# Four-layer GNN kernel in raw Bass: edge direction and metadata of the first layer's sums, placement of the reverse records, and PSUM hand-offs between PE, DVE and ACT

A Trainium2 kernel in raw Bass, reviewed for correctness before it was run.

## The reference

~~~python
import numpy as np
import jax
import jax.numpy as jnp
def _softmax(x, axis=-1):
    return jax.nn.softmax(x, axis=axis)
def _gelu(x):
    return jax.nn.gelu(x, approximate=True)
def _silu(x):
    return jax.nn.silu(x)
def _sigmoid(x):
    return jax.nn.sigmoid(x)
def _layernorm(x, axis=-1, eps=1e-05):
    m = jnp.mean(x, axis=axis, keepdims=True)
    v = jnp.var(x, axis=axis, keepdims=True)
    return (x - m) / jnp.sqrt(v + eps)
def _scatter_add(tgt, idx, src, axis=0):
    return tgt.at[idx].add(src)
def _segment_sum(src, seg, n):
    return jax.ops.segment_sum(src, seg, n)
kernel_name = 'mk_gnn_resnorm_d4_gnn_r32_810305'
def setup_inputs(seed: int=0):
    np.random.seed(seed)
    _w = jnp.asarray
    def _rec_inputs():
        import jax
        import jax.numpy as jnp
        _gk = jax.random.key(seed)
        x = -0.000202 + 1 * jax.random.normal(jax.random.fold_in(_gk, 1), (3125, 64), jnp.float32)
        src = jax.random.randint(jax.random.fold_in(_gk, 2), (50000,), 0, 3125, jnp.int32)
        dst = jnp.minimum((3125 * jax.random.uniform(jax.random.fold_in(_gk, 3), (50000,)) ** 2.0).astype(jnp.int32), 99999)
        _o = jnp.argsort(dst, stable=True)
        src = src[_o]
        dst = dst[_o]
        edge_attr_64 = -9.77346e-05 + 0.999888 * jax.random.normal(jax.random.fold_in(_gk, 12), (50000, 64), jnp.float32)
        edge_type_8 = jax.random.randint(jax.random.fold_in(_gk, 14), (50000,), 0, 8, jnp.int32)
        edge_weight = jax.random.uniform(jax.random.fold_in(_gk, 15), (50000,), jnp.float32, 0.0, 0.0625)
        return (x, src, dst, edge_attr_64, edge_type_8, edge_weight)
    x, src, dst, edge_attr_64, edge_type_8, edge_weight = _rec_inputs()
    def _L0_gnn_setup():
        import jax, jax.numpy as jnp
        import numpy as np
        N = 3125
        E = 50000
        NEG_SLOPE = 0.01
        def spmm(rows, cols, vals, x):
            msgs = x[cols] * vals[:, None]
            return jax.ops.segment_sum(msgs, rows, num_segments=N)
        def tag_layer(x, rows, cols, vals, W, b, k, activation):
            fstack = [x]
            for _ in range(k):
                fstack.append(spmm(rows, cols, vals, fstack[-1]))
            h = jnp.concatenate(fstack, axis=-1)
            h = h @ W.T + b
            if activation:
                h = jnp.where(h >= 0, h, NEG_SLOPE * h)
            return h
        key = jax.random.key(seed)
        ks = jax.random.split(key, 10)
        feats = [64, 128, 128, 64]
        k_hops = 2
        inp = {'x': jax.random.normal(ks[0], (N, feats[0]), dtype=jnp.float32), 'rows': jax.random.randint(ks[1], (E,), 0, N, dtype=jnp.int32), 'cols': jax.random.randint(ks[2], (E,), 0, N, dtype=jnp.int32), 'vals': jax.random.uniform(ks[3], (E,), dtype=jnp.float32) / 16.0}
        for i, (fin, fout) in enumerate(zip(feats[:-1], feats[1:]), start=1):
            din = fin * (k_hops + 1)
            w = jax.random.normal(ks[3 + i], (fout, din), dtype=jnp.float32) * np.float32(np.sqrt(2.0 / (din + fout)))
            inp[f'W{i}'] = w
            inp[f'b{i}'] = jnp.zeros((fout,), dtype=jnp.float32)
        return inp
    _L0_gnn_all = _L0_gnn_setup()
    _L0_gnn_in = {k: v for k, v in _L0_gnn_all.items() if k in ('W1', 'b1', 'W2', 'b2', 'W3', 'b3')}
    del _L0_gnn_all
    def _L1_gnn_setup():
        import jax, jax.numpy as jnp
        import numpy as np
        N_NODES = 50000
        N_EDGES = 50000
        D = 64
        R = 8
        def _rgcn_layer(x, edge_index, edge_type, W, root, bias):
            src, dst = (edge_index[0], edge_index[1])
            h = jnp.einsum('nd,rdf->rnf', x, W)
            msg = h[edge_type, src]
            agg = jax.ops.segment_sum(msg, dst, num_segments=x.shape[0])
            return agg + x @ root + bias
        key = jax.random.key(seed)
        ks = jax.random.split(key, 9)
        adj = jax.random.randint(ks[0], (2, N_EDGES), 0, N_NODES, dtype=jnp.int32)
        features = jax.random.normal(ks[1], (N_NODES, D), dtype=jnp.float32)
        edge_type = jax.random.randint(ks[2], (N_EDGES,), 0, R, dtype=jnp.int32)
        s = 1.0 / np.sqrt(D)
        W1 = jax.random.normal(ks[3], (R, D, D), dtype=jnp.float32) * s
        root1 = jax.random.normal(ks[4], (D, D), dtype=jnp.float32) * s
        b1 = jnp.zeros((D,), dtype=jnp.float32)
        W2 = jax.random.normal(ks[5], (R, D, D), dtype=jnp.float32) * s
        root2 = jax.random.normal(ks[6], (D, D), dtype=jnp.float32) * s
        b2 = jnp.zeros((D,), dtype=jnp.float32)
        return {'adj': adj, 'features': features, 'edge_type': edge_type, 'W1': W1, 'root1': root1, 'b1': b1, 'W2': W2, 'root2': root2, 'b2': b2}
    _L1_gnn_all = _L1_gnn_setup()
    _L1_gnn_in = {k: v for k, v in _L1_gnn_all.items() if k in ('W1', 'root1', 'b1', 'W2', 'root2', 'b2')}
    del _L1_gnn_all
    def _L2_gnn_setup():
        import jax, jax.numpy as jnp
        import numpy as np
        NUM_NODES = 3125
        NUM_HYPEREDGES = 6250
        NNZ = 37500
        IN_DIM = 64
        HID_DIM = 64
        OUT_DIM = 64
        def _hypergraph_conv(x, node_idx, edge_idx, D_inv, B_inv, W, b):
            xt = x @ W
            e = B_inv[:, None] * jax.ops.segment_sum(xt[node_idx], edge_idx, num_segments=NUM_HYPEREDGES)
            out = D_inv[:, None] * jax.ops.segment_sum(e[edge_idx], node_idx, num_segments=NUM_NODES)
            return out + b
        key = jax.random.key(seed)
        k1, k2, k3, k4, k5, k6, k7, k8 = jax.random.split(key, 8)
        x = jax.random.normal(k1, (NUM_NODES, IN_DIM), dtype=jnp.float32)
        node_idx = jax.random.randint(k2, (NNZ,), 0, NUM_NODES, dtype=jnp.int64)
        edge_idx = jax.random.randint(k3, (NNZ,), 0, NUM_HYPEREDGES, dtype=jnp.int64)
        hyperedge_index = jnp.stack([node_idx, edge_idx], axis=0)
        s1 = 1.0 / np.sqrt(IN_DIM)
        s2 = 1.0 / np.sqrt(HID_DIM)
        W1 = jax.random.uniform(k4, (IN_DIM, HID_DIM), jnp.float32, -s1, s1)
        b1 = jax.random.uniform(k5, (HID_DIM,), jnp.float32, -s1, s1)
        W2 = jax.random.uniform(k6, (HID_DIM, OUT_DIM), jnp.float32, -s2, s2)
        b2 = jax.random.uniform(k7, (OUT_DIM,), jnp.float32, -s2, s2)
        return {'x': x, 'hyperedge_index': hyperedge_index, 'W1': W1, 'b1': b1, 'W2': W2, 'b2': b2}
    _L2_gnn_all = _L2_gnn_setup()
    _L2_gnn_in = {k: v for k, v in _L2_gnn_all.items() if k in ('W1', 'b1', 'W2', 'b2')}
    del _L2_gnn_all
    def _L3_gnn_setup():
        import jax, jax.numpy as jnp
        import numpy as np
        N_NODES = 50000
        N_EDGES = 25000
        HID = 64
        def _mpnn_layer(h, efeat, src, dst, W_msg, b_msg, W_app, b_app, residual=True):
            h_src = h[src]
            m = jax.nn.relu(jnp.concatenate([h_src, efeat], axis=-1) @ W_msg + b_msg)
            agg = jax.ops.segment_sum(m, dst, num_segments=h.shape[0])
            h_new = jax.nn.relu(jnp.concatenate([h, agg], axis=-1) @ W_app + b_app)
            if residual:
                h_new = h_new + h
            return h_new
        key = jax.random.key(seed)
        ks = jax.random.split(key, 14)
        s = 1.0 / np.sqrt(2 * HID)
        inp = {'feat': jax.random.normal(ks[0], (N_NODES, HID), jnp.float32), 'efeat': jax.random.normal(ks[1], (N_EDGES, HID), jnp.float32), 'src': jax.random.randint(ks[2], (N_EDGES,), 0, N_NODES, jnp.int32), 'dst': jax.random.randint(ks[3], (N_EDGES,), 0, N_NODES, jnp.int32), 'W1_msg': jax.random.uniform(ks[4], (2 * HID, HID), jnp.float32, -s, s), 'b1_msg': jnp.zeros((HID,), jnp.float32), 'W1_app': jax.random.uniform(ks[5], (2 * HID, HID), jnp.float32, -s, s), 'b1_app': jnp.zeros((HID,), jnp.float32), 'W2_msg': jax.random.uniform(ks[6], (2 * HID, HID), jnp.float32, -s, s), 'b2_msg': jnp.zeros((HID,), jnp.float32), 'W2_app': jax.random.uniform(ks[7], (2 * HID, HID), jnp.float32, -s, s), 'b2_app': jnp.zeros((HID,), jnp.float32)}
        return inp
    _L3_gnn_all = _L3_gnn_setup()
    _L3_gnn_in = {k: v for k, v in _L3_gnn_all.items() if k in ('W1_msg', 'b1_msg', 'W1_app', 'b1_app', 'W2_msg', 'b2_msg', 'W2_app', 'b2_app')}
    del _L3_gnn_all
    return {'x': x, 'src': src, 'dst': dst, 'edge_attr_64': edge_attr_64, 'edge_type_8': edge_type_8, 'edge_weight': edge_weight, 'L0_gnn_W1': _L0_gnn_in['W1'], 'L0_gnn_b1': _L0_gnn_in['b1'], 'L0_gnn_W2': _L0_gnn_in['W2'], 'L0_gnn_b2': _L0_gnn_in['b2'], 'L0_gnn_W3': _L0_gnn_in['W3'], 'L0_gnn_b3': _L0_gnn_in['b3'], 'L1_gnn_W1': _L1_gnn_in['W1'], 'L1_gnn_root1': _L1_gnn_in['root1'], 'L1_gnn_b1': _L1_gnn_in['b1'], 'L1_gnn_W2': _L1_gnn_in['W2'], 'L1_gnn_root2': _L1_gnn_in['root2'], 'L1_gnn_b2': _L1_gnn_in['b2'], 'L2_gnn_W1': _L2_gnn_in['W1'], 'L2_gnn_b1': _L2_gnn_in['b1'], 'L2_gnn_W2': _L2_gnn_in['W2'], 'L2_gnn_b2': _L2_gnn_in['b2'], 'L3_gnn_W1_msg': _L3_gnn_in['W1_msg'], 'L3_gnn_b1_msg': _L3_gnn_in['b1_msg'], 'L3_gnn_W1_app': _L3_gnn_in['W1_app'], 'L3_gnn_b1_app': _L3_gnn_in['b1_app'], 'L3_gnn_W2_msg': _L3_gnn_in['W2_msg'], 'L3_gnn_b2_msg': _L3_gnn_in['b2_msg'], 'L3_gnn_W2_app': _L3_gnn_in['W2_app'], 'L3_gnn_b2_app': _L3_gnn_in['b2_app']}
def reference(x, src, dst, edge_attr_64, edge_type_8, edge_weight, L0_gnn_W1, L0_gnn_b1, L0_gnn_W2, L0_gnn_b2, L0_gnn_W3, L0_gnn_b3, L1_gnn_W1, L1_gnn_root1, L1_gnn_b1, L1_gnn_W2, L1_gnn_root2, L1_gnn_b2, L2_gnn_W1, L2_gnn_b1, L2_gnn_W2, L2_gnn_b2, L3_gnn_W1_msg, L3_gnn_b1_msg, L3_gnn_W1_app, L3_gnn_b1_app, L3_gnn_W2_msg, L3_gnn_b2_msg, L3_gnn_W2_app, L3_gnn_b2_app):
    import jax
    import jax.numpy as jnp
    def _L0_gnn_ref(x, rows, cols, vals, W1, b1, W2, b2, W3, b3):
        import jax, jax.numpy as jnp
        import numpy as np
        N = 3125
        E = 50000
        NEG_SLOPE = 0.01
        def spmm(rows, cols, vals, x):
            msgs = x[cols] * vals[:, None]
            return jax.ops.segment_sum(msgs, rows, num_segments=N)
        def tag_layer(x, rows, cols, vals, W, b, k, activation):
            fstack = [x]
            for _ in range(k):
                fstack.append(spmm(rows, cols, vals, fstack[-1]))
            h = jnp.concatenate(fstack, axis=-1)
            h = h @ W.T + b
            if activation:
                h = jnp.where(h >= 0, h, NEG_SLOPE * h)
            return h
        k = 2
        h = tag_layer(x, rows, cols, vals, W1, b1, k, activation=True)
        h = tag_layer(h, rows, cols, vals, W2, b2, k, activation=True)
        h = tag_layer(h, rows, cols, vals, W3, b3, k, activation=False)
        return h
    def _L1_gnn_ref(adj, features, edge_type, W1, root1, b1, W2, root2, b2):
        import jax, jax.numpy as jnp
        import numpy as np
        N_NODES = 50000
        N_EDGES = 50000
        D = 64
        R = 8
        def _rgcn_layer(x, edge_index, edge_type, W, root, bias):
            src, dst = (edge_index[0], edge_index[1])
            h = jnp.einsum('nd,rdf->rnf', x, W)
            msg = h[edge_type, src]
            agg = jax.ops.segment_sum(msg, dst, num_segments=x.shape[0])
            return agg + x @ root + bias
        x = _rgcn_layer(features, adj, edge_type, W1, root1, b1)
        x = jax.nn.relu(x)
        x = _rgcn_layer(x, adj, edge_type, W2, root2, b2)
        return x
    def _L2_gnn_ref(x, hyperedge_index, W1, b1, W2, b2):
        import jax, jax.numpy as jnp
        import numpy as np
        NUM_NODES = 3125
        NUM_HYPEREDGES = 6250
        NNZ = 37500
        IN_DIM = 64
        HID_DIM = 64
        OUT_DIM = 64
        def _hypergraph_conv(x, node_idx, edge_idx, D_inv, B_inv, W, b):
            xt = x @ W
            e = B_inv[:, None] * jax.ops.segment_sum(xt[node_idx], edge_idx, num_segments=NUM_HYPEREDGES)
            out = D_inv[:, None] * jax.ops.segment_sum(e[edge_idx], node_idx, num_segments=NUM_NODES)
            return out + b
        node_idx = hyperedge_index[0]
        edge_idx = hyperedge_index[1]
        ones = jnp.ones((node_idx.shape[0],), dtype=x.dtype)
        D = jax.ops.segment_sum(ones, node_idx, num_segments=NUM_NODES)
        B = jax.ops.segment_sum(ones, edge_idx, num_segments=NUM_HYPEREDGES)
        D_inv = jnp.where(D > 0, 1.0 / D, 0.0)
        B_inv = jnp.where(B > 0, 1.0 / B, 0.0)
        h = jax.nn.relu(_hypergraph_conv(x, node_idx, edge_idx, D_inv, B_inv, W1, b1))
        y = _hypergraph_conv(h, node_idx, edge_idx, D_inv, B_inv, W2, b2)
        return y
    def _L3_gnn_ref(feat, efeat, src, dst, W1_msg, b1_msg, W1_app, b1_app, W2_msg, b2_msg, W2_app, b2_app):
        import jax, jax.numpy as jnp
        import numpy as np
        N_NODES = 50000
        N_EDGES = 25000
        HID = 64
        def _mpnn_layer(h, efeat, src, dst, W_msg, b_msg, W_app, b_app, residual=True):
            h_src = h[src]
            m = jax.nn.relu(jnp.concatenate([h_src, efeat], axis=-1) @ W_msg + b_msg)
            agg = jax.ops.segment_sum(m, dst, num_segments=h.shape[0])
            h_new = jax.nn.relu(jnp.concatenate([h, agg], axis=-1) @ W_app + b_app)
            if residual:
                h_new = h_new + h
            return h_new
        h1 = _mpnn_layer(feat, efeat, src, dst, W1_msg, b1_msg, W1_app, b1_app)
        h2 = _mpnn_layer(h1, efeat, src, dst, W2_msg, b2_msg, W2_app, b2_app)
        return h2
    edge_index = jnp.stack([src, dst])
    x = _layernorm(x + _L0_gnn_ref(x, src, dst, edge_weight, L0_gnn_W1, L0_gnn_b1, L0_gnn_W2, L0_gnn_b2, L0_gnn_W3, L0_gnn_b3), axis=-1)
    x = _layernorm(x + _L1_gnn_ref(edge_index, x, edge_type_8, L1_gnn_W1, L1_gnn_root1, L1_gnn_b1, L1_gnn_W2, L1_gnn_root2, L1_gnn_b2), axis=-1)
    x = _layernorm(x + _L2_gnn_ref(x, edge_index, L2_gnn_W1, L2_gnn_b1, L2_gnn_W2, L2_gnn_b2), axis=-1)
    x = _layernorm(x + _L3_gnn_ref(x, edge_attr_64, src, dst, L3_gnn_W1_msg, L3_gnn_b1_msg, L3_gnn_W1_app, L3_gnn_b1_app, L3_gnn_W2_msg, L3_gnn_b2_msg, L3_gnn_W2_app, L3_gnn_b2_app), axis=-1)
    return x
_drawn_inputs = setup_inputs
def setup_inputs(seed=0):
    import zlib
    import numpy as np
    out = dict(_drawn_inputs(seed))
    spreads = {'L0_gnn_b1': (0.0, 0.1),
     'L0_gnn_b2': (0.0, 0.1),
     'L0_gnn_b3': (0.0, 0.1),
     'L1_gnn_b1': (0.0, 0.373),
     'L1_gnn_b2': (0.0, 0.766),
     'L3_gnn_b1_msg': (0.0, 0.1),
     'L3_gnn_b1_app': (0.0, 0.1),
     'L3_gnn_b2_msg': (0.0, 0.1),
     'L3_gnn_b2_app': (0.0, 0.317)}
    factors = {'edge_weight': 3.706}
    for name, (base, spread) in spreads.items():
        noise = np.random.default_rng([zlib.crc32(name.encode()), seed]).standard_normal(out[name].shape)
        drawn = base * np.exp(spread * noise) if base else spread * noise
        out[name] = jnp.asarray(drawn.astype(out[name].dtype))
    for name, factor in factors.items():
        out[name] = (out[name] * factor).astype(out[name].dtype)
    return out
~~~

## The kernel before

This version failed with a data race:

~~~text
PsumBankConflict: PSUM bank conflict (core 0): DVE READ(ps) and the earlier PE WRITE(ps) both use PSUM bank 1, partitions 0-31, and nothing orders them: the earlier instruction is PE instruction #6 and engine DVE is only synchronized with PE instructions through #4. Two engines may not access one 2048-byte PSUM bank within the same 32-partition quadrant at the same time, reads included and whether or not their bytes overlap (here partitions 0-127 on PE and 0-127 on DVE): the bank is one single-ported RAM per partition and the hardware does not arbitrate. On trn2 the NEFF runs to completion and NRT reports TRAINIUM_NC_ERROR_TYPE_PSUM_COLLISION (NRT_EXEC_COMPLETED_WITH_ERR, code 1004), a colliding read can return corrupted data and a colliding Activation or DVE write is mostly dropped; measured for every pairing of a PE write, an Activation read or write and a DVE read or write in one block, clean across quadrants and across banks. Order the two with a semaphore wait, or put them on different banks. (neuron-cc's scheduler fences such pairs, in a pass concourse does not run; Tile serializes the accesses to each PSUM bank.)
Prior Instruction I-2275 :  PE Matmult out=[dt.float32@ps_set+512:[[4096, 128], [1, 512]]] in=[dt.bfloat16@zeros_set:[[512, 128], [1, 512]], dt.bfloat16@zeros_set:[[512, 128], [1, 128]]] start_tensor_calc=True stop_tensor_calc=False tile_size=(128, 128) tile_position=(0, 0) 
[cut]
~~~

Parts that the change does not touch are left out, as marked.

~~~python
from contextlib import ExitStack
import concourse.bass as bass
from concourse import mybir
FP32 = mybir.dt.float32
BF16 = mybir.dt.bfloat16
I32 = mybir.dt.int32
ALU = mybir.AluOpType
ACT = mybir.ActivationFunctionType
AX = mybir.AxisListType
P = 128
NODES = 3125
EDGES = 50000
F = 64
HID = 128
TYPES = 8
LN_EPS = 1e-5
SLOPE = 0.01
NB = -(-NODES // P)
FULLB = NODES // P
LASTN = NODES - FULLB * P
ROWS = NB * P
COLS = EDGES // P
TAIL = EDGES - COLS * P
EC = COLS + 1
SENT = NB * P
GRP = 8
RING = 4
TILES = -(-((EDGES + NB * (P - 1)) // P + 1) // (GRP * RING)) * GRP * RING
ITERS = TILES // (GRP * RING)
GPP = TILES // GRP
SLOTS = TILES * P
META = 4
REC = META + F
SCOL = 15
SSTEPS = COLS // (2 * SCOL)
assert SSTEPS * 2 * SCOL == COLS
MCH = 8
MT = TILES // MCH
BANK = 512
NG = 5
GB = NB // NG
assert NG * GB == NB
PASSES = (
    [dict(d=F, w=True)] * 2 + [dict(d=HID, w=True)] * 2 + [dict(d=F, w=True)] * 2
    + [dict(d=F, typed=True)] * 2
    + [dict(d=F, count=True), dict(d=F, count=True, rev=True), dict(d=F), dict(d=F, rev=True)]
    + [dict(d=F, attr=True)] * 2
)
NPASS = len(PASSES)
PROJ = {
    "tag1": dict(k=[HID, F], d=HID, d2=0),
    "tag2": dict(k=[HID, HID, HID], d=HID, d2=0),
    "tag3": dict(k=[HID], d=3 * F, d2=0),
    "rgcn1": dict(k=[F], d=TYPES * F, d2=F),
    "rgcn2": dict(k=[F], d=TYPES * F, d2=F),
    "hyper1": dict(k=[F], d=F, d2=0),
    "hyper2": dict(k=[F], d=F, d2=0),
    "mpnn1": dict(k=[F], d=F, d2=F),
    "app1": dict(k=[F], d=F, d2=0),
    "mpnn2": dict(k=[F], d=F, d2=F),
    "app2": dict(k=[F], d=F, d2=0),
}
_tr = 0
for _i, _p in enumerate(PROJ.values()):
    _p["index"] = _i
    _p["tr0"] = _tr
    _tr += NG * len(_p["k"])
def gnn_kernel(nc, a, out):
    ctx = ExitStack()
    with ctx:
        def sb(name, shape, dt=FP32):
            return ctx.enter_context(nc.sbuf_tensor(name, shape, dt))
        def sem(name):
            return ctx.enter_context(nc.semaphore(name))
        def dram(name, shape, dt=FP32):
            return nc.dram_tensor(name, shape, dt, kind="Internal").ap()
        records = dram("records", (SLOTS, REC))
        records_rev = dram("records_rev", (SLOTS, 2))
        tables = [dram(f"table{n}", (ROWS * (TYPES if q.get("typed") else 1), q["d"]))
                  for n, q in enumerate(PASSES)]
        iota_i = sb("iota_i", [P, P], I32)
        iota_f = sb("iota_f", [P, P])
        part_i = sb("part_i", [P, 1], I32)
        part_f = sb("part_f", [P, 1])
        ident = sb("ident", [P, P])
        below = sb("below", [P, P])
        ones = sb("ones", [P, P])
        zeros = sb("zeros", [P, BANK], BF16)
        tile0_i = sb("tile0_i", [1, TILES], I32)
        tile0_f = sb("tile0_f", [1, TILES])
        src_i = sb("src_i", [P, EC], I32)
        dst_i = sb("dst_i", [P, EC], I32)
        typ_i = sb("typ_i", [P, EC], I32)
        ew = sb("ew", [P, EC])
        slot_i = [sb(f"slot_i{k}", [P, EC], I32) for k in range(2)]
        sel_ring = sb("sel_ring", [P, RING, GRP, P])
        msg_ring = sb("msg_ring", [P, RING, GRP * HID])
        work = sel_ring[:, :, :, :].rearrange("p s g c -> p (s g c)")[:, 0:10 * EC].rearrange("p (n c) -> p n c", n=10)
        blk_f = [work[:, k, :] for k in (0, 1)]
        loc_f = [work[:, k, :] for k in (2, 3)]
        row_f = [work[:, k, :] for k in (4, 5)]
        typed_f = work[:, 6, :]
        blk_i, low_i, tmp_a = (work[:, k, :].bitcast(I32) for k in (7, 8, 9))
        rec_ring = msg_ring[:, :, :].rearrange("p s c -> p (s c)")[:, 0:2 * SCOL * REC]\
            .rearrange("p (h c r) -> p h c r", h=2, c=SCOL)
        recr_ring = sb("recr_ring", [P, 2, SCOL, 2])
        slot_ring = sb("slot_ring", [P, 2, SCOL], I32)
        tot = sb("tot", [P, NB + 1])
        base = sb("base", [P, NB + 1])
        padded_i = sb("padded_i", [P, NB + 1], I32)
        padded_f = sb("padded_f", [P, NB + 1])
        start = [sb(f"start{k}", [P, NB + 1]) for k in range(2)]
        tblk = sb("tblk", [1, TILES])
        blk64 = [sb(f"blk64_{k}", [1, TILES], I32) for k in range(2)]
        blk128 = sb("blk128", [1, TILES], I32)
        row_src = sb("row_src", [P, TILES], I32)
        row_typed = sb("row_typed", [P, TILES], I32)
        row_dst = sb("row_dst", [P, TILES], I32)
        loc_dst = sb("loc_dst", [P, TILES])
        loc_src = sb("loc_src", [P, TILES])
        weight = sb("weight", [P, TILES])
        rev_meta = sb("rev_meta", [P, TILES, 2])
        idx_ring = sb("idx_ring", [P, RING, GRP], I32)
        area = sb("area", [P, 16900])
        eq = area[:, 0:(NB + 1) * EC // 2 + 1].bitcast(BF16)[:, 0:(NB + 1) * EC]\
            .rearrange("p (b c) -> p b c", b=NB + 1)
        o = 5200
        cum = area[:, o:o + (NB + 1) * EC].rearrange("p (b c) -> p b c", b=NB + 1)
        chunk = [area[:, k * MT * REC:(k + 1) * MT * REC].rearrange("p (t r) -> p t r", r=REC)
                 for k in range(2)]
        wide = area[:, 0:NB * TYPES * F].rearrange("p (b d) -> p b d", b=NB)
        attr_ring = area[:, 12800:12800 + RING * GRP * F].rearrange("p (s g f) -> p s g f", s=RING, g=GRP)
        relu_ring = area[:, 14848:14848 + RING * GRP * F].rearrange("p (s g) -> p s g", s=RING)
        attrT = area[0:F, 0:GRP * P]
        def nodes(name, d):
            return sb(name, [P, NB, d])
        x = nodes("x", F)
        xf = nodes("xf", HID)
        agg = nodes("agg", HID)
        h1 = area[:, 0:NB * HID].rearrange("p (b d) -> p b d", b=NB)
        hop = area[:, NB * HID:2 * NB * HID].rearrange("p (b d) -> p b d", b=NB)
        part = area[:, 2 * NB * HID:3 * NB * HID].rearrange("p (b d) -> p b d", b=NB)
        t64 = nodes("t64", F)
        r64 = nodes("r64", F)
        h64 = nodes("h64", F)
        xT = sb("xT", [P, 3, GB * P])
        mean = sb("mean", [P, NB])
        var = sb("var", [P, NB])
        std = sb("std", [P, NB])
# ... lines 150 to 152 left out
        inv = [sb(f"inv{k}", [P, NB]) for k in range(2)]
        w_tag1a = sb("w_tag1a", [HID, HID])
        w_tag1b = sb("w_tag1b", [F, HID])
        w_tag2 = sb("w_tag2", [HID, 3, HID])
        w_tag3 = sb("w_tag3", [HID, 3, F])
# ... lines 158 to 171 left out
        ps = ctx.enter_context(nc.psum_tensor("ps", [P, 8 * BANK], FP32))
# ... lines 173 to 178 left out
        x_in = sem("x_in")
        weights_in = sem("weights_in")
        pool_steps = sem("pool_steps")
        pe_steps = sem("pe_steps")
        iota_made = sem("iota_made")
        consts_made = sem("consts_made")
        fill_made = sem("fill_made")
        filled = sem("filled")
        dve_step = sem("dve_step")
        totals_made = sem("totals_made")
        totals_summed = sem("totals_summed")
        ranked = sem("ranked")
        rec_made = sem("rec_made")
        attr_in = [sem(f"attr_in{k}") for k in range(2)]
        scattered = [sem(f"scattered{k}") for k in range(2)]
        chunk_in = [sem(f"chunk_in{k}") for k in range(2)]
        chunk_used = sem("chunk_used")
        rev_in = sem("rev_in")
        meta_made = sem("meta_made")
        table_stored = sem("table_stored")
        table_made = sem("table_made")
        acc_zeroed = sem("acc_zeroed")
        idx_ready = sem("idx_ready")
        gathered = [sem(f"gathered{k}") for k in range(RING)]
        sel_ready = sem("sel_ready")
        summed = sem("summed")
        acc_done = sem("acc_done")
        acc_saved = sem("acc_saved")
        acc_copied = sem("acc_copied")
        att_loaded = [sem(f"att_loaded{k}") for k in range(RING)]
        att_turned = sem("att_turned")
        att_ready = sem("att_ready")
        att_projected = sem("att_projected")
        att_added = sem("att_added")
        att_relu = sem("att_relu")
        proj_in = sem("proj_in")
        turned = sem("turned")
# ... lines 216 to 225 left out
        FILLED = 16 * 2 * -(-TILES // (2 * SCOL))
        N_EDGE_LOADS, N_WEIGHTS = 8, 32
        block = ctx.enter_context(nc.Block())
        @block.sync
        def _(sp):
# ... lines 231 to 237 left out
            for c in range(0, TILES, 2 * SCOL):
                n = min(2 * SCOL, TILES - c)
                sp.dma_start(table[:, c:c + n, :],
                             rec_ring[:, :, :, :].rearrange("p h c r -> p (h c) r")[:, 0:n, :]).then_inc(filled, 16)
            table = records_rev.rearrange("(p t) r -> p t r", p=P)
            for c in range(0, TILES, 2 * SCOL):
                n = min(2 * SCOL, TILES - c)
                sp.dma_start(table[:, c:c + n, :],
                             recr_ring[:, :, :, :].rearrange("p h c r -> p (h c) r")[:, 0:n, :]).then_inc(filled, 16)
            sp.dma_start(x[:, 0:FULLB, :], a["x"][0:FULLB * P, :].rearrange("(b p) f -> p b f", p=P)).then_inc(x_in, 16)
            sp.dma_start(x[0:LASTN, FULLB, :], a["x"][FULLB * P:NODES, :]).then_inc(x_in, 16)
# ... lines 249 to 269 left out
            def load_attr(i, h, first=False):
                if first:
                    sp.wait_ge(filled, FILLED)
                else:
                    sp.wait_ge(scattered[h], 16 * SCOL * i)
                sp.dma_start(rec_ring[:, h, :, META:REC],
                             attr[:, bass.ds(i * 2 * SCOL + h * SCOL, SCOL), :]).then_inc(attr_in[h], 16)
            for h in range(2):
                load_attr(0, h, first=True)
            with sp.Fori(1, SSTEPS) as i:
                for h in range(2):
                    load_attr(i, h)
            sp.wait_ge(scattered[0], 16 * SCOL * SSTEPS)
            sp.dma_start(rec_ring[0:TAIL, 0, 0, META:REC], a["edge_attr"][COLS * P:EDGES, :]).then_inc(attr_in[0], 16)
            sp.wait_ge(table_made, 1)
            sp.dma_start(tables[0].rearrange("(p b) d -> p (b d)", p=P),
                         x[:, :, :].rearrange("p b d -> p (b d)")).then_inc(table_stored, 16)
            sp.wait_ge(scattered[0], 16 * (SCOL * SSTEPS + 1))
            sp.wait_ge(scattered[1], 16 * SCOL * SSTEPS)
            sp.wait_ge(ranked, 2)
            table = records.rearrange("(p t) r -> p t r", p=P)
            for c in range(MCH):
                if c >= 2:
                    sp.wait_ge(chunk_used, c - 1)
                sp.dma_start(chunk[c % 2], table[:, c * MT:(c + 1) * MT, :]).then_inc(chunk_in[c % 2], 16)
            sp.wait_ge(scattered[0], 16 * (2 * SCOL * SSTEPS + 2))
            sp.wait_ge(scattered[1], 16 * 2 * SCOL * SSTEPS)
            sp.dma_start(rev_meta[:, :, :].rearrange("p t r -> p (t r)"),
                         records_rev.rearrange("(p t) r -> p (t r)", p=P)).then_inc(rev_in, 16)
            staged = {2: h1, 3: hop, 6: wide, 7: wide}
            for n in range(NPASS):
# ... lines 301 to 319 left out
        def _(pool):
            nc.gpsimd.iota(iota_i[:, :], pattern=[[1, P]], base=0, channel_multiplier=0).then_inc(iota_made, 1)
            nc.gpsimd.iota(part_i[:, :], pattern=[[0, 1]], base=0, channel_multiplier=1).then_inc(iota_made, 1)
            nc.gpsimd.iota(tile0_i[:, :], pattern=[[P, TILES]], base=0, channel_multiplier=0).then_inc(iota_made, 1)
            def put(table, rec, h, j, n=P):
                nc.gpsimd.indirect_dma_start(
                    out=table, out_offset=bass.IndirectOffsetOnAxis(ap=slot_ring[:, h, j:j + 1], axis=0),
                    in_=rec[:, h, j, :], in_offset=None).then_inc(scattered[h], 16)
            pool.wait_ge(filled, FILLED)
            with pool.Fori(0, SSTEPS) as i:
# ... lines 330 to 338 left out
            with pool.Fori(0, SSTEPS) as i:
                for h in range(2):
                    pool.wait_ge(rec_made, i * 2 + (2 * SSTEPS + 1 + h + 1))
                    pool.sem_inc(pool_steps, 1)
                    for j in range(SCOL):
                        put(records_rev, recr_ring, h, j)
            pool.wait_ge(rec_made, 4 * SSTEPS + 2)
            put(records_rev, recr_ring, 0, 0)
            for n, q in enumerate(PASSES):
                pool.wait_ge(table_stored, 16 * (n + 1))
                g0 = GPP * n
                with pool.Fori(0, ITERS) as i:
                    for s in range(RING):
                        pool.wait_ge(idx_ready, i * RING + (g0 + s + 1))
                        pool.sem_inc(pool_steps, 1)
                        for j in range(GRP):
                            nc.gpsimd.indirect_dma_start(
                                out=msg_ring[:, s, j * q["d"]:(j + 1) * q["d"]], out_offset=None, in_=tables[n],
                                in_offset=bass.IndirectOffsetOnAxis(ap=idx_ring[:, s, j:j + 1], axis=0),
                            ).then_inc(gathered[s], 16)
        @block.tensor
        def _(pe):
            for k in range(2):
                pe.wait_ge(totals_made, k + 1)
                nc.tensor.matmul(ps[:, 0:NB + 1], below[:, :], tot[:, :], start=True, stop=True)
                nc.tensor.matmul(ps[:, BANK:BANK + NB + 1], ones[:, :], tot[:, :], start=True, stop=True)\
                    .then_inc(totals_summed, 1)
            pe.wait_ge(consts_made, 1)
            pe.wait_ge(weights_in, 16 * (N_WEIGHTS - 3))
            def zero_acc(n):
                q = PASSES[n]
                banks = 8 if q.get("count") else -(-NB * q["d"] // BANK)
                for k in range(banks):
                    last = nc.tensor.matmul(ps[:, k * BANK:(k + 1) * BANK], zeros[:, 0:P], zeros[:, :],
                                            start=True, stop=False, skip_group_check=True)
                last.then_inc(acc_zeroed, 1)
                if n == 0:
                    nc.tensor.matmul(ps[:, 0:1], zeros[:, 0:P], zeros[:, 0:1],
                                     start=False, stop=False, skip_group_check=True).then_inc(summed, RING)
            def sum_group(n, i, s):
                q = PASSES[n]
                d = q["d"]
                offsets = (blk128 if d == HID else blk64[1 if q.get("rev") else 0])
                _, at = nc.values_load_multi_w_load_instructions(
                    offsets[0:1, bass.ds(i * (RING * GRP) + s * GRP, GRP)], engines=[mybir.EngineType.PE],
                    min_val=0, max_val=(NB - 1) * d, skip_runtime_bounds_check_because="blocks are 0..24")
                if q.get("attr"):
                    l0 = GPP * (n - (NPASS - 2))
                    pe.wait_ge(att_relu, i * RING + (l0 + s + 1))
                else:
                    pe.wait_ge(gathered[s], i * (16 * GRP) + 16 * GRP * (ITERS * n + 1))
                pe.wait_ge(sel_ready, i * RING + (GPP * n + s + 1))
                for j in range(GRP):
                    rhs = (relu_ring if q.get("attr") else msg_ring)[:, s, j * d:(j + 1) * d]
# ... lines 393 to 398 left out
            def turn_attr(l, i, s, first=False):
                n = NPASS - 2 + l
                pe.wait_ge(att_loaded[s], i * 16 + 16 * (ITERS * l + 1))
                if not first:
                    pe.wait_ge(att_ready, i * RING + (GPP * l + s))
                pe.sem_inc(pe_steps, 1)
                for j in range(GRP):
                    last = nc.tensor.transpose(ps[0:F, ATT0 + j * P:ATT0 + (j + 1) * P], attr_ring[:, s, j, :], ident[:, :])
                last.then_inc(att_turned, 1)
            def project_attr(l, i, s, first=False):
                pe.wait_ge(att_ready, i * RING + (GPP * l + s + 1))
                if not first:
                    pe.wait_ge(att_added, i * RING + (GPP * l + s))
                m0 = MSG0 + BANK * (s % 2)
                for j in range(GRP):
# ... lines 414 to 416 left out
            def run_pass(n):
                q = PASSES[n]
                if n:
                    pe.wait_ge(acc_saved, n)
                if n == 1:
                    pe.wait_ge(acc_copied, 1)
                zero_acc(n)
                if q.get("attr"):
# ... lines 425 to 443 left out
                nc.tensor.matmul(ps[:, 0:1], zeros[:, 0:P], zeros[:, 0:1],
                                 start=False, stop=False, skip_group_check=True).then_inc(acc_done, 1)
            def project(name, inputs, weights, bias=None, weights2=None, bias2=None):
                q = PROJ[name]
                d = q["d"]
                pitch = 256 if d == 3 * F else d
                for g in range(NG):
                    m = q["index"] * NG + g
                    for k, (of, kd) in enumerate(zip(inputs, q["k"])):
                        t = q["tr0"] + g * len(q["k"]) + k
                        if g == 0 and k == 0:
                            pe.wait_ge(proj_in, q["index"] + 1)
                        if t:
                            pe.wait_ge(turned_sb, t)
                        for b in range(GB):
                            last = nc.tensor.transpose(ps[0:kd, TR0 + b * P:TR0 + (b + 1) * P],
                                                       of[:, g * GB + b, 0:kd], ident[:, :])
                        last.then_inc(turned, 1)
                    pe.wait_ge(turned_sb, q["tr0"] + (g + 1) * len(q["k"]))
                    if m:
                        pe.wait_ge(product_out, m)
                    for b in range(GB):
                        for c0, w, bi, dd in ((b * pitch, weights, bias, d), (SECOND0 + b * F, weights2, bias2, F)):
# ... lines 467 to 480 left out
            project("tag1", [xf, agg], [w_tag1a[:, :], w_tag1b[:, :]], b_tag1[:, :])
            pe.wait_ge(product_out, NG * 1)
            run_pass(2)
            run_pass(3)
            project("tag2", [h1, hop, agg], [w_tag2[:, k, :] for k in range(3)], b_tag2[:, :])
            project("tag3", [xf], [flat(w_tag3)], b_tag3[:, :])
            pe.wait_ge(product_out, NG * 3)
            run_pass(4)
            run_pass(5)
            project("rgcn1", [x], [flat(w_rel[0])], None, [w_root[0][:, :]], b_root[0][:, :])
            pe.wait_ge(product_out, NG * 4)
            run_pass(6)
            project("rgcn2", [h64], [flat(w_rel[1])], None, [w_root[1][:, :]], b_root[1][:, :])
            pe.wait_ge(product_out, NG * 5)
            run_pass(7)
            project("hyper1", [x], [w_hyp[0][:, :]])
            pe.wait_ge(product_out, NG * 6)
            run_pass(8)
            run_pass(9)
            project("hyper2", [h64], [w_hyp[1][:, :]])
            pe.wait_ge(product_out, NG * 7)
            run_pass(10)
            run_pass(11)
            project("mpnn1", [x], [w_msgh[0][:, :]], b_msg[0][:, :], [w_apph[0][:, :]], b_app[0][:, :])
            pe.wait_ge(product_out, NG * 8)
            run_pass(12)
            project("app1", [agg], [w_appa[0][:, :]])
            project("mpnn2", [h64], [w_msgh[1][:, :]], b_msg[1][:, :], [w_apph[1][:, :]], b_app[1][:, :])
            pe.wait_ge(product_out, NG * 10)
            run_pass(13)
            project("app2", [agg], [w_appa[1][:, :]])
        @block.scalar
        def _(act):
            def make_records(key, i, h, waited, n=SCOL):
                c = bass.ds(i * (2 * SCOL) + h * SCOL, n)
                if waited is not None:
                    act.wait_ge(scattered[h], waited)
                if key == 0:
                    nc.scalar.copy(rec_ring[:, h, 0:n, 0], row_f[1][:, c])
                    nc.scalar.copy(rec_ring[:, h, 0:n, 1], loc_f[0][:, c])
                    nc.scalar.copy(rec_ring[:, h, 0:n, 2], ew[:, c])
                    nc.scalar.copy(rec_ring[:, h, 0:n, 3], typed_f[:, c])
                else:
                    nc.scalar.copy(recr_ring[:, h, 0:n, 0], row_f[0][:, c])
                    nc.scalar.copy(recr_ring[:, h, 0:n, 1], loc_f[1][:, c])
                nc.scalar.copy(slot_ring[:, h, 0:n], slot_i[key][:, c]).then_inc(rec_made, 1)
            act.wait_ge(ranked, 1)
            act.wait_ge(filled, FILLED)
            for h in range(2):
                make_records(0, 0, h, None)
            with act.Fori(1, SSTEPS) as i:
                for h in range(2):
                    make_records(0, i, h, i * (16 * SCOL))
            make_records(0, SSTEPS, 0, 16 * SCOL * SSTEPS, n=1)
            act.wait_ge(ranked, 2)
            used = [16 * (SCOL * SSTEPS + 1), 16 * SCOL * SSTEPS]
            with act.Fori(0, SSTEPS) as i:
                for h in range(2):
                    make_records(1, i, h, i * (16 * SCOL) + used[h])
            make_records(1, SSTEPS, 0, 16 * (2 * SCOL * SSTEPS + 1), n=1)
            def turn_out(name):
                q = PROJ[name]
                for g in range(NG):
                    for k, kd in enumerate(q["k"]):
                        t = q["tr0"] + g * len(q["k"]) + k
                        m = q["index"] * NG + g
                        act.wait_ge(turned, t + 1)
                        if m:
                            act.wait_ge(product, m)
                        nc.scalar.copy(xT[0:kd, k, :], ps[0:kd, TR0:TR0 + GB * P]).then_inc(turned_sb, 1)
            def make_std(n):
                act.wait_ge(var_made, n)
                nc.scalar.activation(std[:, :], var[:, :], ACT.Sqrt).then_inc(std_made, 1)
            def attr_out(l, i, s, first=False):
                act.wait_ge(att_turned, i * RING + (GPP * l + s + 1))
                if not first:
                    act.wait_ge(att_projected, i * RING + (GPP * l + s))
                nc.scalar.copy(attrT, ps[0:F, ATT0:ATT0 + GRP * P]).then_inc(att_ready, 1)
            def attr_pass(l):
                attr_out(l, 0, 0, first=(l == 0))
                def steps(i, last=False):
                    for s in range(RING):
                        act.wait_ge(att_added, i * RING + (GPP * l + s + 2))
                        nc.scalar.activation(relu_ring[:, s, :], relu_ring[:, s, :], ACT.Relu).then_inc(att_relu, 1)
                        if not (last and s == RING - 1):
                            ni, ns = (i, s + 1) if s + 1 < RING else (i + 1, 0)
                            attr_out(l, ni, ns)
                with act.Fori(0, ITERS - 1) as i:
                    steps(i)
                steps(ITERS - 1, last=True)
            act.wait_ge(acc_done, 1)
            nc.scalar.copy(xf[:, :, F:HID], ps[:, 0:NB * F].rearrange("p (b d) -> p b d", d=F)).then_inc(acc_copied, 1)
            turn_out("tag1")
            turn_out("tag2")
            turn_out("tag3")
            make_std(1)
            turn_out("rgcn1")
            turn_out("rgcn2")
            make_std(2)
            turn_out("hyper1")
            turn_out("hyper2")
            make_std(3)
            turn_out("mpnn1")
            attr_pass(0)
            turn_out("app1")
            turn_out("mpnn2")
            attr_pass(1)
            turn_out("app2")
            make_std(4)
        @block.vector
        def _(dve):
# ... lines 592 to 599 left out
            v.memset(typ_i[:, COLS:EC], 0).then_inc(fill_made, 1)
            v.memset(ew[:, COLS:EC], 0.0).then_inc(fill_made, 1)
            v.memset(x[:, FULLB, :], 0.0).then_inc(fill_made, 1)
            step(v.memset(rec_ring[:, :, :, :], 0.0))
            step(v.memset(recr_ring[:, :, :, :], 0.0))
            v.memset(rec_ring[:, :, :, 1], -1.0).then_inc(fill_made, 1)
            v.memset(recr_ring[:, :, :, 1], -1.0).then_inc(fill_made, 1)
            v.memset(b_tag3[:, F:3 * F], 0.0)
            v.memset(ones[:, :], 1.0)
# ... lines 609 to 613 left out
            v.tensor_scalar(ident[:, :], iota_f[:, :], part_f[:, 0:1], None, ALU.is_equal)
            v.tensor_scalar(below[:, :], iota_f[:, :], part_f[:, 0:1], None, ALU.is_gt).then_inc(consts_made, 1)
            dve.wait_ge(edges_in, 16 * N_EDGE_LOADS)
            for k, key in ((0, dst_i), (1, src_i)):
# ... lines 618 to 624 left out
            for k in range(2):
                with dve.Fori(0, NB + 1) as b:
                    v.tensor_scalar(eq[:, bass.ds(b, 1), :].rearrange("p a c -> p (a c)"), blk_f[k][:, :],
                                    iota_f[:, bass.ds(b, 1)], None, ALU.is_equal).then_inc(dve_step, 1)
                    dve.wait_ge(dve_step, b + (done[0] + 1))
                    row = eq[:, bass.ds(b, 1), :].rearrange("p a c -> p (a c)")
# ... lines 631 to 635 left out
                dve.wait_ge(totals_summed, k + 1)
                step(v.tensor_scalar(padded_i[:, :], ps[:, BANK:BANK + NB + 1], float(P - 1), None, ALU.add))
                step(v.tensor_scalar(padded_i[:, :], padded_i[:, :], 7, 7, ALU.logical_shift_right,
                                     ALU.logical_shift_left))
# ... lines 640 to 642 left out
                step(v.scalar_tensor_tensor(base[:, :], ps[:, 0:NB + 1], -1.0, start[k][:, :], ALU.add, ALU.add))
                with dve.Fori(0, NB + 1) as b:
                    c = cum[:, bass.ds(b, 1), :].rearrange("p a c -> p (a c)")
                    v.scalar_tensor_tensor(c, c, base[:, bass.ds(b, 1)],
                                           eq[:, bass.ds(b, 1), :].rearrange("p a c -> p (a c)"),
                                           ALU.add, ALU.mult)
                dve.drain()
                step(v.tensor_reduce(blk_f[k][:, :], cum.rearrange("p b c -> p c b"), AX.X, ALU.add))
                step(v.tensor_copy(slot_i[k][:, :], blk_f[k][:, :]))
                v.tensor_scalar(low_i[:, :], slot_i[k][:, :], P - 1, None, ALU.bitwise_and)
                step(v.tensor_scalar(blk_i[:, :], slot_i[k][:, :], 7, None, ALU.logical_shift_right))
                v.scalar_tensor_tensor(slot_i[k][:, :], low_i[:, :], float(TILES), blk_i[:, :], ALU.mult, ALU.add)\
                    .then_inc(ranked, 1)
                step(v.memset(tblk[:, :], 0.0))
                for b in range(1, NB):
                    step(v.scalar_tensor_tensor(tblk[:, :], tile0_f[:, :], start[k][0:1, b:b + 1], tblk[:, :],
                                                ALU.is_ge, ALU.add))
                step(v.tensor_scalar(blk64[k][:, :], tblk[:, :], float(F), None, ALU.mult))
                if k == 0:
                    v.tensor_scalar(blk128[:, :], tblk[:, :], float(HID), None, ALU.mult)
            dve.wait_ge(x_in, 32)
            step(v.tensor_copy(xf[:, :, 0:F], x[:, :, :]))
            v.engine_nop().then_inc(table_made, 1)
            for c in range(MCH):
                dve.wait_ge(chunk_in[c % 2], 16 * (c // 2 + 1))
                t = slice(c * MT, (c + 1) * MT)
                v.tensor_copy(row_src[:, t], chunk[c % 2][:, :, 0])
                v.tensor_copy(loc_dst[:, t], chunk[c % 2][:, :, 1])
                v.tensor_copy(weight[:, t], chunk[c % 2][:, :, 2])
                v.tensor_copy(row_typed[:, t], chunk[c % 2][:, :, 3]).then_inc(chunk_used, 1)
            dve.wait_ge(rev_in, 16)
            v.tensor_copy(row_dst[:, :], rev_meta[:, :, 0])
            step(v.tensor_copy(loc_src[:, :], rev_meta[:, :, 1]))
            def prepare(n, i, s):
                q = PASSES[n]
                g = GPP * n + s
                c0 = i * (RING * GRP) + s * GRP
                dve.wait_ge(summed, i * RING + (g + 1))
                v.tensor_copy(idx_ring[:, s, :], index_of(q)[:, bass.ds(c0, GRP)]).then_inc(idx_ready, 1)
                place = loc_src if q.get("rev") else loc_dst
                for j in range(GRP):
                    c = bass.ds(c0 + j, 1)
                    if q.get("w"):
                        last = v.tensor_scalar(sel_ring[:, s, j, :], iota_f[:, :], place[:, c], weight[:, c],
                                               ALU.is_equal, ALU.mult)
                    else:
                        last = v.tensor_scalar(sel_ring[:, s, j, :], iota_f[:, :], place[:, c], None, ALU.is_equal)
                last.then_inc(sel_ready, 1)
            def run_pass(n):
                if PASSES[n].get("attr"):
                    l = n - (NPASS - 2)
# ... lines 694 to 708 left out
                else:
                    with dve.Fori(0, ITERS) as i:
                        for s in range(RING):
                            prepare(n, i, s)
                dve.wait_ge(acc_done, n + 1)
            def sums(n):
                d = PASSES[n]["d"]
# ... lines 716 to 728 left out
            def layernorm(z, n):
# ... lines 730 to 733 left out
                step(v.tensor_reduce(var[:, :], x[:, :, :], AX.X, ALU.add))
                v.tensor_scalar(var[:, :], var[:, :], 1.0 / F, LN_EPS, ALU.mult, ALU.add).then_inc(var_made, 1)
                dve.wait_ge(std_made, n)
                step(v.reciprocal(rstd[:, :], std[:, :]))
# ... lines 738 to 740 left out
            def leaky(to):
# ... lines 742 to 744 left out
                return post
            def copy_to(to, to2=None):
                def post(b, first, second):
                    if to2 is not None:
# ... lines 749 to 758 left out
            run_pass(0)
            v.tensor_copy(t64[:, :, :], sums(0)).then_inc(acc_saved, 1)
            signal(table_made)
            run_pass(1)
            dve.wait_ge(acc_copied, 1)
            v.tensor_copy(agg[:, :, 0:F], sums(1)).then_inc(acc_saved, 1)
            signal(proj_in)
            drain_products("tag1", leaky(h1))
            signal(table_made)
            run_pass(2)
            v.tensor_copy(hop, sums(2)).then_inc(acc_saved, 1)
            signal(table_made)
            run_pass(3)
            v.tensor_copy(agg[:, :, :], sums(3)).then_inc(acc_saved, 1)
            signal(proj_in)
            drain_products("tag2", leaky(xf))
# ... lines 775 to 780 left out
            run_pass(4)
            v.tensor_tensor(t64[:, :, :], sums(4), part[:, :, F:2 * F], ALU.add).then_inc(acc_saved, 1)
            signal(table_made)
            run_pass(5)
            v.tensor_tensor(h64[:, :, :], sums(5), part[:, :, 0:F], ALU.add).then_inc(acc_saved, 1)
            dve.wait_ge(acc_saved, 6)
            step(v.tensor_tensor(h64[:, :, :], h64[:, :, :], x[:, :, :], ALU.add))
            layernorm(h64[:, :, :], 1)
# ... lines 789 to 791 left out
            run_pass(6)
            v.tensor_tensor(h64[:, :, :], sums(6), r64[:, :, :], ALU.add).then_inc(acc_saved, 1)
            dve.wait_ge(acc_saved, 7)
            step(v.tensor_scalar(h64[:, :, :], h64[:, :, :], 0.0, None, ALU.max))
            signal(proj_in)
            drain_products("rgcn2", copy_to(wide, r64))
            signal(table_made)
            run_pass(7)
            v.tensor_tensor(h64[:, :, :], sums(7), r64[:, :, :], ALU.add).then_inc(acc_saved, 1)
            dve.wait_ge(acc_saved, 8)
            step(v.tensor_tensor(h64[:, :, :], h64[:, :, :], x[:, :, :], ALU.add))
            layernorm(h64[:, :, :], 2)
# ... lines 804 to 806 left out
            for k in range(2):
                n = 8 + 2 * k
                run_pass(n)
                if k == 0:
                    inverse_degree(0)
                v.tensor_tensor(t64[:, :, :], sums(n), wide_of(inv[0][:, :]), ALU.mult).then_inc(acc_saved, 1)
                signal(table_made)
                run_pass(n + 1)
                if k == 0:
                    inverse_degree(1)
                v.tensor_tensor(h64[:, :, :], sums(n + 1), wide_of(inv[1][:, :]), ALU.mult).then_inc(acc_saved, 1)
                dve.wait_ge(acc_saved, n + 2)
                bias = b_hyp[k][:, :].unsqueeze(1).to_broadcast([P, NB, F])
                step(v.tensor_tensor(h64[:, :, :], h64[:, :, :], bias, ALU.add))
# ... lines 821 to 835 left out
            run_pass(12)
            v.tensor_copy(agg[:, :, 0:F], sums(12)).then_inc(acc_saved, 1)
            signal(proj_in)
            drain_products("app1", applied(x, h64))
# ... lines 840 to 842 left out
            run_pass(13)
            v.tensor_copy(agg[:, :, 0:F], sums(13)).then_inc(acc_saved, 1)
            signal(proj_in)
            drain_products("app2", applied(h64, h64))
# ... lines 847 to 850 left out
def kernel(**inputs):
# ... lines 852 to 876 left out
    for name, v in arrays.items():
        feeds["in_" + name] = v
        aps[name] = nc.dram_tensor("in_" + name, v.shape, mybir.dt.from_np(v.dtype), kind="ExternalInput").ap()
    out = nc.dram_tensor("out_0", (NODES, F), FP32, kind="ExternalOutput").ap()
# ... lines 881 to 884 left out
~~~

## The change

The TAG layer gathers `x[dst]` and sums by `src`, so its six passes now run on the src-sorted order. The edge weight moves into the reverse records (`RMETA = 4`), the forward records shrink to three metadata columns, and `blk128` is taken from the src-sorted blocks. The reverse metadata now lies in the shared `area` buffer. PE waits for `blocks_made` before it zeroes the accumulators, and ACT takes its copy of the first hop only after DVE has saved its own, so no two engines are in one PSUM bank together.

~~~diff
--- before.py
+++ after.py
@@ -28,9 +28,10 @@
 TILES = -(-((EDGES + NB * (P - 1)) // P + 1) // (GRP * RING)) * GRP * RING
 ITERS = TILES // (GRP * RING)
 GPP = TILES // GRP
 SLOTS = TILES * P
-META = 4
+META = 3
+RMETA = 4
 REC = META + F
 SCOL = 15
 SSTEPS = COLS // (2 * SCOL)
 assert SSTEPS * 2 * SCOL == COLS
@@ -40,9 +41,9 @@
 NG = 5
 GB = NB // NG
 assert NG * GB == NB
 PASSES = (
-    [dict(d=F, w=True)] * 2 + [dict(d=HID, w=True)] * 2 + [dict(d=F, w=True)] * 2
+    [dict(d=F, w=True, rev=True)] * 2 + [dict(d=HID, w=True, rev=True)] * 2 + [dict(d=F, w=True, rev=True)] * 2
     + [dict(d=F, typed=True)] * 2
     + [dict(d=F, count=True), dict(d=F, count=True, rev=True), dict(d=F), dict(d=F, rev=True)]
     + [dict(d=F, attr=True)] * 2
 )
@@ -74,9 +75,9 @@
             return ctx.enter_context(nc.semaphore(name))
         def dram(name, shape, dt=FP32):
             return nc.dram_tensor(name, shape, dt, kind="Internal").ap()
         records = dram("records", (SLOTS, REC))
-        records_rev = dram("records_rev", (SLOTS, 2))
+        records_rev = dram("records_rev", (SLOTS, RMETA))
         tables = [dram(f"table{n}", (ROWS * (TYPES if q.get("typed") else 1), q["d"]))
                   for n, q in enumerate(PASSES)]
         iota_i = sb("iota_i", [P, P], I32)
         iota_f = sb("iota_f", [P, P])
@@ -102,9 +103,9 @@
         typed_f = work[:, 6, :]
         blk_i, low_i, tmp_a = (work[:, k, :].bitcast(I32) for k in (7, 8, 9))
         rec_ring = msg_ring[:, :, :].rearrange("p s c -> p (s c)")[:, 0:2 * SCOL * REC]\
             .rearrange("p (h c r) -> p h c r", h=2, c=SCOL)
-        recr_ring = sb("recr_ring", [P, 2, SCOL, 2])
+        recr_ring = sb("recr_ring", [P, 2, SCOL, RMETA])
         slot_ring = sb("slot_ring", [P, 2, SCOL], I32)
         tot = sb("tot", [P, NB + 1])
         base = sb("base", [P, NB + 1])
         padded_i = sb("padded_i", [P, NB + 1], I32)
@@ -118,17 +119,17 @@
         row_dst = sb("row_dst", [P, TILES], I32)
         loc_dst = sb("loc_dst", [P, TILES])
         loc_src = sb("loc_src", [P, TILES])
         weight = sb("weight", [P, TILES])
-        rev_meta = sb("rev_meta", [P, TILES, 2])
         idx_ring = sb("idx_ring", [P, RING, GRP], I32)
         area = sb("area", [P, 16900])
         eq = area[:, 0:(NB + 1) * EC // 2 + 1].bitcast(BF16)[:, 0:(NB + 1) * EC]\
             .rearrange("p (b c) -> p b c", b=NB + 1)
         o = 5200
         cum = area[:, o:o + (NB + 1) * EC].rearrange("p (b c) -> p b c", b=NB + 1)
         chunk = [area[:, k * MT * REC:(k + 1) * MT * REC].rearrange("p (t r) -> p t r", r=REC)
                  for k in range(2)]
+        rev_meta = area[:, 8000:8000 + TILES * RMETA].rearrange("p (t r) -> p t r", r=RMETA)
         wide = area[:, 0:NB * TYPES * F].rearrange("p (b d) -> p b d", b=NB)
         attr_ring = area[:, 12800:12800 + RING * GRP * F].rearrange("p (s g f) -> p s g f", s=RING, g=GRP)
         relu_ring = area[:, 14848:14848 + RING * GRP * F].rearrange("p (s g) -> p s g", s=RING)
         attrT = area[0:F, 0:GRP * P]
@@ -193,9 +194,9 @@
         scattered = [sem(f"scattered{k}") for k in range(2)]
         chunk_in = [sem(f"chunk_in{k}") for k in range(2)]
         chunk_used = sem("chunk_used")
         rev_in = sem("rev_in")
-        meta_made = sem("meta_made")
+        blocks_made = sem("blocks_made")
         table_stored = sem("table_stored")
         table_made = sem("table_made")
         acc_zeroed = sem("acc_zeroed")
         idx_ready = sem("idx_ready")
@@ -364,8 +365,9 @@
                 nc.tensor.matmul(ps[:, BANK:BANK + NB + 1], ones[:, :], tot[:, :], start=True, stop=True)\
                     .then_inc(totals_summed, 1)
             pe.wait_ge(consts_made, 1)
             pe.wait_ge(weights_in, 16 * (N_WEIGHTS - 3))
+            pe.wait_ge(blocks_made, 1)
             def zero_acc(n):
                 q = PASSES[n]
                 banks = 8 if q.get("count") else -(-NB * q["d"] // BANK)
                 for k in range(banks):
@@ -517,13 +519,13 @@
                     act.wait_ge(scattered[h], waited)
                 if key == 0:
                     nc.scalar.copy(rec_ring[:, h, 0:n, 0], row_f[1][:, c])
                     nc.scalar.copy(rec_ring[:, h, 0:n, 1], loc_f[0][:, c])
-                    nc.scalar.copy(rec_ring[:, h, 0:n, 2], ew[:, c])
-                    nc.scalar.copy(rec_ring[:, h, 0:n, 3], typed_f[:, c])
+                    nc.scalar.copy(rec_ring[:, h, 0:n, 2], typed_f[:, c])
                 else:
                     nc.scalar.copy(recr_ring[:, h, 0:n, 0], row_f[0][:, c])
                     nc.scalar.copy(recr_ring[:, h, 0:n, 1], loc_f[1][:, c])
+                    nc.scalar.copy(recr_ring[:, h, 0:n, 2], ew[:, c])
                 nc.scalar.copy(slot_ring[:, h, 0:n], slot_i[key][:, c]).then_inc(rec_made, 1)
             act.wait_ge(ranked, 1)
             act.wait_ge(filled, FILLED)
             for h in range(2):
@@ -567,9 +569,9 @@
                             attr_out(l, ni, ns)
                 with act.Fori(0, ITERS - 1) as i:
                     steps(i)
                 steps(ITERS - 1, last=True)
-            act.wait_ge(acc_done, 1)
+            act.wait_ge(acc_saved, 1)
             nc.scalar.copy(xf[:, :, F:HID], ps[:, 0:NB * F].rearrange("p (b d) -> p b d", d=F)).then_inc(acc_copied, 1)
             turn_out("tag1")
             turn_out("tag2")
             turn_out("tag3")
@@ -657,22 +659,21 @@
                 for b in range(1, NB):
                     step(v.scalar_tensor_tensor(tblk[:, :], tile0_f[:, :], start[k][0:1, b:b + 1], tblk[:, :],
                                                 ALU.is_ge, ALU.add))
                 step(v.tensor_scalar(blk64[k][:, :], tblk[:, :], float(F), None, ALU.mult))
-                if k == 0:
-                    v.tensor_scalar(blk128[:, :], tblk[:, :], float(HID), None, ALU.mult)
+            v.tensor_scalar(blk128[:, :], tblk[:, :], float(HID), None, ALU.mult).then_inc(blocks_made, 1)
             dve.wait_ge(x_in, 32)
             step(v.tensor_copy(xf[:, :, 0:F], x[:, :, :]))
             v.engine_nop().then_inc(table_made, 1)
             for c in range(MCH):
                 dve.wait_ge(chunk_in[c % 2], 16 * (c // 2 + 1))
                 t = slice(c * MT, (c + 1) * MT)
                 v.tensor_copy(row_src[:, t], chunk[c % 2][:, :, 0])
                 v.tensor_copy(loc_dst[:, t], chunk[c % 2][:, :, 1])
-                v.tensor_copy(weight[:, t], chunk[c % 2][:, :, 2])
-                v.tensor_copy(row_typed[:, t], chunk[c % 2][:, :, 3]).then_inc(chunk_used, 1)
+                v.tensor_copy(row_typed[:, t], chunk[c % 2][:, :, 2]).then_inc(chunk_used, 1)
             dve.wait_ge(rev_in, 16)
             v.tensor_copy(row_dst[:, :], rev_meta[:, :, 0])
+            v.tensor_copy(weight[:, :], rev_meta[:, :, 2])
             step(v.tensor_copy(loc_src[:, :], rev_meta[:, :, 1]))
             def prepare(n, i, s):
                 q = PASSES[n]
                 g = GPP * n + s
~~~

## The check

The check is the build for the chip, then a run in the instruction-level simulator with its race detector on. The run must end, and the outputs must be finite and agree with the reference within bounds. The ways it can end:

A. it passes
B. a data race: two accesses to the same memory (SBUF, PSUM or DRAM) that nothing orders, a PSUM bank conflict among them
C. a semaphore race: a wait that different increments can meet, or an increment or clear that is not ordered with a wait and can change what the wait sees
D. deadlock or hang: instructions wait on each other for ever, whether the build finds the cycle, the simulator stops, or the run times out
E. NaN or inf turns up in an output or on the way
F. wrong values: finite, but they differ from the reference by more than the check allows
G. a read of memory that was never written or still holds another tile's data, or an access out of bounds
H. the build refuses the kernel: no space, an operand or instruction that the hardware rules do not allow, or a check of the builder such as low-precision accumulation
I. the chip stops the program with an error

## The review, before the run

**The reported PSUM conflict.** DVE reads banks 0 and 1 for `padded_i` and `base` in both rounds of k. PE's next writes to them were the matmuls of `zero_acc(0)`. PE now stops at `pe.wait_ge(blocks_made, 1)`. The only increment is on the `blk128` write, after the k loop and after both reads, each wrapped in `step`. Round 1's totals wait for `totals_made` 2, which DVE raises after round 0's reads. Closed. The same wait orders PE's register loads of `blk64` and `blk128`, which come before the `gathered` and `sel_ready` waits. There is no cycle: DVE needs nothing from PE between `totals_summed` 2 and `blocks_made`.

**ACT and DVE both reading the sums of pass 0.** ACT now waits for `acc_saved` 1, raised by DVE's own copy into `t64`. PE's pass 1 waits for `acc_saved` 1 and `acc_copied` 1. DVE's next PSUM read comes after `acc_done` 2. `acc_saved` rises once per pass, so `pe.wait_ge(acc_saved, n)` and the later waits for 6, 7, 8 and n + 2 agree.

**Direction.** The reference has rows = src and cols = dst. Rev passes use `loc_src` and `blk64[1]`, and by its earlier use `index_of` should give `row_dst`. HID passes use `blk128`, now made from the k = 1 `tblk`; every HID pass is rev. `weight` comes from column 2 of the reverse records, so it is in src order. No non-rev pass has `w`.

**`rev_meta` inside `area`.** TILES = 416 and MT = 52. The chunks take 2·52·67 = 6968 columns; `rev_meta` takes 8000 to 9664. They are disjoint. `cum` (5200 to 15366) overlaps, but SP has passed `ranked` 2, raised after the last read of `cum`. `part` (6400 to 9600) and `wide` are written later by DVE itself, after the copies out and the final `step`.

**Record layout.** `rec_ring` needs 2·15·67 = 2010 of 4096 columns. The attribute load uses `META:REC`, still 64 wide. Column 3 of `recr_ring` is covered by its zero memset, so neither fill nor scatter reads unwritten bytes. Empty slots keep loc −1 and weight 0.

**Counts.** `rec_made` reaches 4·SSTEPS + 2, as Pool expects. `scattered[0]` reaches 16·(2·SCOL·SSTEPS + 2), matching SP's wait. The new `ew` copy precedes the `slot_ring` copy that carries the increment. `chunk_used` still rises once per chunk, now on the `row_typed` copy from column 2. `summed` starts at RING, so group G waits until group G−4 is finished with its slot.

**Reuse of `sel_ring` and `msg_ring`.** `work` and `rec_ring` alias them. DVE's first `prepare` follows `rev_in`, which follows all scatters, which follow ACT's last copy. Ordered.

**Same-engine reads on DVE.** The `weight` and `row_dst` copies are followed by the stepped `loc_src` copy before `prepare` reads them.

**Build.** SBUF use falls: the separate 3328-byte `rev_meta` goes and `recr_ring` grows by 240 bytes. `meta_made` has no use in the shown code.

**Doubtful places.**
- The 48 padding edges of the last column get block 25. `tblk` counts only b = 1 to 24, so their tile is summed into block 24. Weight 0 protects the TAG passes. The typed, count and attr passes need their loc outside 0 to 127, but `SENT` has low bits 0. The lines that make `loc_f` are not shown. If nothing there treats SENT specially, node 3072 comes out wrong.
- ACT waits for `att_added` at s + 2 and PE at s. With one priming increment this is exactly the two-bank rotation of `MSG0`; without it ACT deadlocks. The DVE side is not shown.
- `leaky` must not take two PSUM inputs: the Trainium skill's "PSUM — Partial Sum Buffer" says the second is read as zeros. Its body is not shown.

All three are outside the change. The earlier run stopped before reaching `leaky` or the attribute passes. The padding edges' loc deserves the least trust.

A 0.50, B 0.16, C 0.03, D 0.06, E 0.02, F 0.17, G 0.03, H 0.02, I 0.01

Forecast: A.

## The result

The version passed the check.

## Why

**Accumulator clear against DVE's last reads of the totals.** The earlier run decides what was wrong here. Its message shows a matmul on `zeros_set` writing `ps` at column 512, which is bank 1, against a DVE read of that bank.

The count fits if each `matmul` call is one instruction. The totals loop issues four, and `zero_acc(0)` clears bank 0 with #5 and bank 1 with #6. DVE was synchronized through #4, the totals of the second round, so the read fits that round's `padded_i`.

In the old code PE passed from those totals to `zero_acc(0)` behind `consts_made` and `weights_in` only. Neither depends on DVE's reads. PE now stops at `pe.wait_ge(blocks_made, 1)`. Its one increment sits on the `blk128` write, after the `for k in range(2)` loop and so after both PSUM reads of both rounds. An increment inside round 0 would let PE through before round 1's reads.

The same wait orders PE's loads of `blk64` and `blk128`. In `sum_group` these stand before the `gathered` and `sel_ready` waits.

**First hop, read by two engines.** `sums(0)` covers 25·64 = 1600 columns, which is four banks. DVE and ACT both read them, and previously both waited only for `acc_done` 1. The tool text counts two reads as a conflict. ACT now waits with `act.wait_ge(acc_saved, 1)`, raised by DVE's copy into `t64`. PE waits for `acc_saved` 1 and `acc_copied` 1 before it clears for pass 1. The old wait with only the first fix in place was not run.

**Direction.** The reference calls the TAG layer with rows = `src`, so sums go by `src`. Three things had to move together:
- `rev=True` selects `loc_src` and `blk64[1]`, and presumably the gather rows through `index_of`, whose body is left out.
- `weight` now comes from `rev_meta[:, :, 2]`, in src order.
- `blk128` now uses the `tblk` of round 1.

Had `blk128` stayed under `if k == 0`, the HID passes would have added src-sorted tiles into dst-sorted blocks. The values would be finite and wrong. That was not run, and the old direction never got as far as a comparison.

**`rev_meta` in `area`.** TILES is 416 and MT is 52. The two chunks end at column 2·52·67 = 6968, and `rev_meta` covers 8000 to 9664. The gap matters because SP waits for `chunk_used` only up to 6 of 8 before it loads `rev_meta`. An offset below 6968 could overwrite a chunk that DVE still reads. `cum` overlaps, but `sp.wait_ge(ranked, 2)` comes after its last read.

**Record columns.** ACT writes columns 0 to 2 of `recr_ring`. Column 3 keeps the zero of the memset, so the four-column scatter reads no unwritten bytes.

**Not settled.** The bodies of `step`, `index_of`, `leaky` and the lines that make `loc_f` are left out. The pass puts their results within the bounds but does not show how the 48 padding edges stay out of node 3072. The bounds are not printed either, so a small error in that one row is not strictly excluded. No run isolates one part of the diff.

## On a chip

The pass does not settle the accuracy of `ACT.Sqrt` in `make_std`, which all four normalizations use: the Trainium skill's "ScalarE: Activation LUTs" gives the chip's square root a loose table budget and a measured error of up to 58 ULP on [1,2). Whether the simulator models that table, and the kernel's time on a chip, rest on nothing shown.

## The review in hindsight

The forecast was right. The deciding step was to place the new increment after the reads it must cover: "The only increment is on the `blk128` write, after the k loop and after both reads". It then checked that DVE needs nothing from PE between `totals_summed` 2, which PE raises before its new wait, and that increment, which closes the deadlock the new wait could have brought.

The `area` paragraph was also done with numbers, 6968 against 8000. It did not state why the gap is needed: SP's `rev_meta` load is not held behind the last two `chunk_used` increments.

Much of the doubt went to places the change does not touch. The padding edges were a fair question, because the lines that decide `loc_f` are left out, and the pass does not explain them.

## What to carry to other kernels

When PSUM banks pass from a setup phase to an accumulation phase, look for a wait that stands after the last read of the old contents by every engine, on every loop trip. Here the waits on constants and weights did not order those reads. Two engines that both read one bank in the same 32-partition quadrant need an order as well: by the tool text, reads conflict with reads. When a sum changes its direction, check together the gather index, the placement index, the block offsets and every per-edge value.
